# A change to a kernel

A Trainium2 kernel in raw Bass for eight cores. Each change is traced through the code before it is run; then its result is given, and at the end why.

## The inputs

The reference program's inputs, by name, type and shape, before any split over the cores:

~~~text
L0_attn_a_x: float32 [4, 512, 256]
L0_attn_a_qkv_w: float32 [16, 48]
L0_attn_a_conv_w0: float32 [8, 1, 3, 3]
L0_attn_a_conv_b0: float32 [8]
L0_attn_a_conv_w1: float32 [8, 1, 3, 3]
L0_attn_a_conv_b1: float32 [8]
L0_attn_a_proj_w: float32 [16, 16]
L0_attn_a_proj_b: float32 [16]
L0_attn_a_ln_w: float32 [16]
L0_attn_a_ln_b: float32 [16]
L0_attn_b_w_qkv: float32 [768, 256]
L0_attn_b_b_qkv: float32 [768]
L0_ffn_gate_W_packed: int32 [2048, 128]
L0_ffn_gate_scales: float32 [2048, 8]
L0_ffn_up_W_packed: int32 [2048, 128]
L0_ffn_up_scales: float32 [2048, 8]
L0_ffn_down_W_packed: int32 [256, 1024]
L0_ffn_down_scales: float32 [256, 64]
~~~

## The kernel

This version passes the check below. Parts that the changes do not touch are left out, as marked.

~~~python
from contextlib import ExitStack
import numpy as np
import concourse.bass as bass
from concourse import mybir
P = 128
CORES = 8
PAIR = 2
ROWS, D = 512, 256
RT = ROWS // P
OWN = ROWS // PAIR
QT = OWN // P
GRP = 32
OGRP = GRP // PAIR
KT = D // P
CH = 16
HCH = CH // 2
WIN = 8
HALVES = D // (WIN * CH)
WG = RT * HALVES
BLK = WIN * HCH
F = 2048
NCH = F // P
QB = 32
NH, HD = 16, 16
HG = P // HD
OW = 64
OUT = 2 * (HD + 1)
PR = 3
EPS = 1e-5
NEG = -1e30
X_EXP = 11
W_EXP = 12
I_EXP = -8
WB_EXP = 6
MAX_EXP = 8
MQK, MKQ = 2 * P, P // PAIR
C_ID = 0
C_MQK = C_ID + P
C_MKQ = C_MQK + MQK
C_COS = C_MKQ + MKQ
C_SIN = C_COS + ROWS
C_BOTH = C_SIN + ROWS
C_ALL = C_BOTH + OUT
QK_STRIP = {1: (0, 512), 0: (512, 256)}
KQ_STRIP = {0: (0, 256), 1: (256, 192), 3: (448, 64), 2: (512, 128)}
STRIPS = 640
PICKED = 4
MATRICES = ("gate", "up", "down")
QUARTERS = 4
PIECE = F // QUARTERS
PIECES = ((0, 0), (1, 0), (0, 1), (1, 1), (2, 0), (0, 2), (1, 2), (2, 1), (2, 2), (0, 3), (1, 3), (2, 3))
READY = {piece: n + 1 for n, piece in enumerate(PIECES)}
EARLY = 6
# ... lines 54 to 60 stand in the diff
a_qkv_ready a_qkv_out a_prod_dve a_prod_pool a_halved_dve a_halved_pool a_summed a_score_shifted a_exp_ready a_prob_ready a_xn_biased
a_branch_ready a_branch_t_ready a_branch_t_out a_second_t_out pb_wide_ready a_proj_ready
a_att_out a_sq_ready a_att_var a_weighted a_tok_ready a_stored0 a_stored1
gate_ready up_ready square_ready cubic_ready tanh_ready inter_ready inter_hi_ready inter_lo_ready
down_used down_finished f_done
b_weights_f32_in wb_hi_ready wb_lo_ready
b_qk_projected b_rope_sum b_rope_ready b_hi_ready b_lo_ready b_max_row_in
b_picked b_picked_out b_spilled0 b_spilled1 b_spilled2 b_spilled3 b_stacked0 b_stacked1 b_heads_set
b_v_ready b_v_out b_vhi_ready b_vlo_ready b_qk_ready b_max_taken b_max_scaled b_max_t_ready b_max_hi b_max_lo
b_max_in0 b_max_in1 b_kq_ready b_exp_ready b_phi_ready b_plo_ready b_plo_shared b_av_done
b_o_out b_o_t_ready
""".split()
LASTING = """
x_taken x_rows_in attn_b_weights_in a_back0 a_back1 codes_decoded weight_f32_ready weight_hi_ready weight_lo_ready x_out_stored
""".split() + [f"codes_in{n}" for n in range(len(PIECES))]
def program(nc, x, x_rows, a_qkv_blocks, a_shifted_blocks, a_proj_blocks, a_taps, a_conv_bias, a_proj_w, a_rows,
            b_qkv_t, b_bias_t, bv_row, ring_rows, head_picks, gate_words, gate_scale_t, up_words,
            up_scale_t, down_words, down_scale_t, consts, scratch, spill, out):
    f32, f16, bf16, i32 = mybir.dt.float32, mybir.dt.float16, mybir.dt.bfloat16, mybir.dt.int32
    ALU = mybir.AluOpType
    ACT = mybir.ActivationFunctionType
    AX = mybir.AxisListType
    ctx = ExitStack()
    with ctx:
        def sb(name, shape, dt=f32):
            return ctx.enter_context(nc.sbuf_tensor(name, shape, dt))
        s = {}
        for name in SIGNALS + LASTING:
            s[name] = ctx.enter_context(nc.semaphore(name))
        stage_signals = range(s[SIGNALS[0]].num, s[SIGNALS[-1]].num + 1)
        assert len(stage_signals) == len(SIGNALS)
        con = sb("con", [P, C_ALL])
        ident = con[:, C_ID:C_ID + P]
        cos_t = con[:, C_COS:C_COS + ROWS]
        sin_t = con[:, C_SIN:C_SIN + ROWS]
        both_parts = con[:, C_BOTH:C_BOTH + OUT]
        masks = sb("masks", [P, P + MQK + MKQ], bf16)
        eye_bf, mask_qk, mask_kq = masks[:, 0:P], masks[:, P:P + MQK], masks[:, P + MQK:P + MQK + MKQ]
        bd1 = sb("bd1", [P, 4, WIN, HCH])
        bd2 = sb("bd2", [P, 3 + 3, WIN, HCH])
        shifted = sb("shifted", [P, 3, WIN, HCH])
        bdp = sb("bdp", [P, WIN, CH])
        conv = sb("conv", [P, 2, 3, HCH])
        proj = sb("proj", [CH, CH])
        pb_wide = sb("pb_wide", [P, ROWS])
        conv_bias = sb("conv_bias", [CH, 1])
        conv_bias_wide = sb("conv_bias_wide", [CH, P])
        a_row = sb("a_row", [P, 3, CH])
        pb_, lw, lb = (a_row[:, n, :] for n in range(3))
        wb_hi = sb("wb_hi", [P, KT, 5, NH * HD], f16)
        wb_lo = sb("wb_lo", [P, KT, 5, NH * HD], f16)
        bqk = sb("bqk", [P, 2, 2, 2])
        picks = sb("picks", [P, PICKED, 2, 2, 4 * HD], f16)
        bv = sb("bv", [P, NH, HD])
        w_hi = [sb(f"w_hi{m}", [P, 2 * F], f16) for m in range(3)]
# ... lines 116 to 121 stand in the diff
        c_th = sb("c_th", [P, 1])
        c_dn = sb("c_dn", [P, 1])
        zeros = sb("zeros", [1, ROWS], f16)
        half_neg = sb("half_neg", [P, RT])
        row_memory = sb("row_memory", [P, 4 * RT * D])
        X, xn = (row_memory[:, n * RT * D:(n + 1) * RT * D].rearrange("p (j d) -> p j d", j=RT) for n in range(2))
        xh, xl = (row_memory[:, (6 + n) * ROWS:(7 + n) * ROWS].bitcast(f16).rearrange("p (k r) -> p k r", k=KT)
                  for n in range(2))
        stats = sb("stats", [P, RT, 6])
        mv = sb("mv", [P, RT, 2])
        veps = sb("veps", [P, RT])
        rstd = sb("rstd", [P, RT])
        PRODUCTS = 2 * WG * WIN * WIN * HCH
        CODES_AT = PRODUCTS
        QKV_AT = CODES_AT + 4 * F
        TEMPS_AT = QKV_AT + 2 * F
        arena = sb("arena", [P, TEMPS_AT + 3 * RT * D])
        arena_at = [0]
        def part(shape, dt=f32):
            n = int(np.prod(shape[1:]))
            size = n if dt in (f32, i32) else n // 2
            at = arena_at[0]
            arena_at[0] = at + size
            assert arena_at[0] <= TEMPS_AT + 3 * RT * D
            v = arena[0:shape[0], at:at + size]
            if dt != f32:
                v = v.bitcast(dt)
            names = "abcd"[:len(shape) - 1]
            if len(names) == 1:
                return v
            return v.rearrange(f"p ({' '.join(names)}) -> p {' '.join(names)}",
                               **{k: n for k, n in zip(names, shape[1:])})
        banks = ctx.enter_context(nc.psum_tensor("banks", [P, 8, 512], f32))
        def bank(i, n=1):
            return banks[:, i:i + n, :].rearrange("p a b -> p (a b)")
        def chain(eng, sem):
            count = [0]
            def link(ins):
                count[0] += 1
                ins.then_inc(sem, 1)
                eng.wait_ge(sem, count[0])
            return link
        def ln_gather(dve, link, tiles):
            for j in tiles:
                ins = nc.vector.bn_aggr(mv[:, j, :], stats[:, j, :])
            link(ins)
            here = slice(tiles[0], tiles[-1] + 1)
            nc.vector.tensor_scalar(veps[:, here], mv[:, here, 1], EPS, 2.0 ** (-2 * X_EXP), ALU.add, ALU.mult
                                    ).then_inc(s["var_ready"], 1)
        def ln_root(pool, tiles, n=0):
            pool.wait_ge(s["var_ready"], n + 1)
            here = slice(tiles[0], tiles[-1] + 1)
            nc.gpsimd.tensor_tensor(rstd[:, here], veps[:, here], half_neg[:, here], ALU.pow).then_inc(s["rstd_ready"], 1)
        def ln_apply(dve, src, tiles, n=0):
            dve.wait_ge(s["rstd_ready"], n + 1)
            for j in tiles:
                nc.vector.tensor_scalar(xn[:, j, :], src[:, j, :], mv[:, j, 0:1], rstd[:, j:j + 1],
                                        ALU.subtract, ALU.mult).then_inc(s["xn_ready"], 1)
        def keep_clock(o, count):
            for _ in range(count):
                nc.tensor.matmul(o, w_hi[0][:, F - P:F], w_hi[0][:, F - ROWS:F], start=True, stop=True)
        def turned_bank(n, kt):
            return bank((6, 4)[n] + kt)
        def transpose_rows(pe, columns, wait_products, parts):
            keep_clock(bank(0), wait_products)
            for n, tiles in enumerate(parts):
                for j in tiles:
                    pe.wait_ge(s["xn_ready"], j + 1)
                    for kt in range(KT):
                        ins = nc.tensor.transpose(turned_bank(n, kt)[:, j * P:(j + 1) * P], columns(xn[:, j, :], kt), ident)
                ins.then_inc(s["xt_ready"], 1)
                keep_clock(bank(0), 1)
        xna = sb("xna", [P, RT, D])
        a_back = xna
        a_stats = sb("a_stats", [P, RT, 6])
        a_mv = sb("a_mv", [P, RT, 2])
        a_veps = sb("a_veps", [P, RT])
# ... lines 199 to 252 left out
        def decode_codes(dve, link, n):
# ... lines 254 to 259 left out
            if n in VALUES_BY_POOL:
                nc.vector.tensor_scalar(sc, sc, rpow2[:, m:m + 1], None, ALU.mult)
# ... lines 262 to 264 left out
        def decode_values(eng, op, n):
# ... lines 266 to 272 left out
            for nib in range(2):
                if m < 2:
# ... lines 275 to 277 left out
                    for e in range(2):
                        if n in VALUES_BY_POOL:
                            ins = op.tensor_tensor(ov[:, e], v[:, e], g[:, e], ALU.mult)
                        else:
                            ins = op.scalar_tensor_tensor(ov[:, e], v[:, e], factor, g[:, e], ALU.mult, ALU.mult)
                else:
# ... lines 284 to 286 left out
                    if n in VALUES_BY_POOL:
                        ins = op.tensor_tensor(ov, v, g, ALU.mult)
                    else:
                        ins = op.scalar_tensor_tensor(ov, v, factor, g, ALU.mult, ALU.mult)
# ... lines 291 to 311 left out
        def products(eng, op, stage, mine, signal):
            br = stage % 2
            q, k, v = (window_view(qkv[br], br, w) for w in range(3))
            for g in mine:
# ... lines 316 to 327 left out
                op.tensor_tensor(prod[br][:, :, g].rearrange("p a (b c) -> p a b c", b=WIN), a, b, ALU.mult
# ... lines 329 to 336 left out
            p = prod[stage % 2][:, :, 2 * n:2 * n + 2]
            op.tensor_tensor(p[:, 0:HCH // 2], p[:, 0:HCH // 2], p[:, HCH // 2:], ALU.add).then_inc(s[signal], 1)
        def add_attention(dve, n):
            dve.wait_ge(s["x_rows_in"], 16)
            dve.wait_ge(s[f"a_back{n}"], 16 * QT)
            for j in range(n * QT, (n + 1) * QT):
                nc.vector.tensor_tensor(X[:, j], X[:, j], a_back[:, j], ALU.add).then_inc(s["x_taken"], 1)
        def prepare():
            with nc.Block() as block:
                @block.sync
                def _(sp):
                    def load_piece(n):
                        m, c2 = PIECES[n]
                        w, sc = ((gate_words, gate_scale_t), (up_words, up_scale_t), (down_words, down_scale_t))[m]
                        cols = slice(c2 * PIECE, (c2 + 1) * PIECE)
                        done = s[f"codes_in{n}"]
                        if m < 2:
                            sp.dma_start(words[m][:, cols], w[:, cols]).then_inc(done, 16)
                            sp.dma_start(scale[m][:, cols], sc[:, cols].unsqueeze(1).broadcast_to(
                                [D // QB, QB // 2, PIECE])).then_inc(done, 16)
                        else:
                            w_to, sc_to = codes_of(n)
                            for c in (2 * c2, 2 * c2 + 1):
                                sp.dma_start(sc_to[:, c % 2 * D:(c % 2 + 1) * D],
                                             sc[8 * c:8 * c + 8].unsqueeze(1).broadcast_to([8, QB // 2, D])
                                             ).then_inc(done, 16)
                            sp.dma_start(w_to.rearrange("p (c h) -> p c h", h=D),
                                         w.rearrange("(c p) h -> p c h", p=P)[:, 2 * c2:2 * c2 + 2]).then_inc(done, 16)
                    def attn_a(dst, src):
                        sp.dma_start(dst, src).then_inc(s["attn_a_weights_in"], 16)
                    for j in range(RT):
                        sp.dma_start(X[:, j], x[0, j * P:(j + 1) * P]).then_inc(s[f"a_x_in{j}"], 16)
                    sp.dma_start(con[:, 0:C_COS], consts[:, 0:C_COS]).then_inc(s["consts_in"], 16)
                    blocks = a_qkv_blocks.rearrange("p (b w t c) -> p b w t c", b=2, w=3, c=HCH)
                    attn_a(bd1[:, 0:3], blocks[:, 0])
                    attn_a(shifted[:].rearrange("p a b c -> p (a b c)"), a_shifted_blocks)
                    attn_a(conv[:].rearrange("p a b c -> p (a b c)"),
                           a_taps.unsqueeze(0).broadcast_to([P, 2 * 3 * HCH]))
                    attn_a(bd2[:, 0:3], blocks[:, 1])
                    attn_a(bdp[:].rearrange("p a b -> p (a b)"), a_proj_blocks)
                    attn_a(conv_bias[:], a_conv_bias)
                    attn_a(proj[:], a_proj_w)
                    attn_a(a_row[:].rearrange("p a b -> p (a b)"), a_rows.unsqueeze(0).broadcast_to([P, 3 * CH]))
                    for m, sc in enumerate((gate_scale_t, up_scale_t, down_scale_t)):
                        sp.dma_start(raw_scales[:, m, :], sc.rearrange("a (b n) -> (a b) n", n=P)
                                     ).then_inc(s["raw_scales_in"], 16)
                    for n, (m, c2) in enumerate(PIECES):
                        if m < 2 or c2 == 0:
                            load_piece(n)
                    sp.dma_start(con[:, C_COS:], consts[:, C_COS:]).then_inc(s["tables_in"], 16)
                    sp.dma_start(bqk[:].rearrange("p a b c -> p (a b c)"), b_bias_t
                                 ).then_inc(s["attn_b_weights_in"], 16)
                    sp.dma_start(picks[:].rearrange("p n w l m -> p (n w l m)"), head_picks
                                 ).then_inc(s["attn_b_weights_in"], 16)
                    sp.dma_start(bv[:].rearrange("p a b -> p (a b)"), bv_row.unsqueeze(0).broadcast_to([P, NH * HD])
                                 ).then_inc(s["attn_b_weights_in"], 16)
                    sp.wait_ge(s["a_xn_ready"], RT)
                    sp.dma_start(X, x_rows.rearrange("(j p) w -> p j w", p=P)).then_inc(s["x_rows_in"], 16)
                    sp.wait_ge(s["a_summed"], 4 * 4)
                    for n, (m, c2) in enumerate(PIECES):
                        if m == 2 and c2:
                            load_piece(n)
                    t4 = tok.rearrange("p (j c w) -> p j c w", j=RT, c=CH)
                    back = scratch.rearrange("c (q w) -> c q w", w=D)
                    for j in range(RT):
                        dst = scratch[:, j * P * CH:(j + 1) * P * CH].rearrange("c (p w) -> p c w", w=CH)
                        sp.wait_ge(s["a_tok_ready"], j + 1)
                        sp.dma_start(dst, t4[:, j]).then_inc(s[f"a_stored{j // QT}"], 16)
                    for o in range(PAIR):
                        sp.wait_ge(s[f"a_stored{o}"], 16 * QT)
                        for t in range(QT):
                            sp.dma_start(a_back[:, QT * o + t],
                                         back[t * CH // QT:(t + 1) * CH // QT, o * OGRP:(o + 1) * OGRP]
                                         ).then_inc(s[f"a_back{o}"], 16)
                    sp.wait_ge(s["x_rows_in"], 16)
                    sp.wait_ge(s["tables_in"], 16)
                    sp.wait_ge(s["attn_b_weights_in"], 16 * 3)
                @block.gpsimd
# ... lines 415 to 427 stand in the diff
                            if st == stage:
                                halve(pool, nc.gpsimd, stage, n, "a_halved_pool")
                    products_and_halves(0)
                    products_and_halves(1)
                    weight_lo(pool, 0)
                    pool.wait_ge(s["a_xt_ready"], 1)
                    xt3 = xna[:].rearrange("p j (t c) -> p (j t) c", c=CH)
                    nc.gpsimd.tensor_tensor(xt3, xt3, lb.unsqueeze(1).broadcast_to([P, RT * CH, CH]), ALU.add
                                            ).then_inc(s["a_xn_biased"], 1)
                    pool.wait_ge(s["a_prob_ready"], 1)
                    products_and_halves(2)
                    pool.wait_ge(s["a_prob_ready"], 2)
                    products_and_halves(3)
                    weight_lo(pool, 1)
                    decode_values(pool, nc.gpsimd, 2)
                    for m in range(2):
                        pool.wait_ge(s["a_att_out"], m + 1)
                        a3 = att[:, m * RT * D // 2:(m + 1) * RT * D // 2].rearrange("p (t c) -> p t c", c=CH)
                        nc.gpsimd.tensor_tensor(a3, a3, lw.unsqueeze(1).broadcast_to([P, RT * CH // 2, CH]), ALU.mult
                                                ).then_inc(s["a_weighted"], 1)
                    decode_values(pool, nc.gpsimd, EARLY - 3)
                    weight_lo(pool, 2)
                    weight_lo(pool, EARLY - 3)
                    weight_lo(pool, EARLY - 2)
                @block.scalar
                def _(act):
                    scale_a = float(HCH) ** -0.5
                    act.wait_ge(s["a_xt_ready"], 1)
                    for kt in range(KT):
                        nc.scalar.copy(xta[:, kt, :], bank(6 + kt)).then_inc(s["a_xt_out"], 1)
                    for kt in range(KT):
                        nc.scalar.copy(xtp[:, :, kt].rearrange("p a (i r) -> p a i r", r=4),
                                       bank(6 + kt).rearrange("p (i a r) -> p a i r", a=WIN, r=4)
                                       ).then_inc(s["a_xt_placed"], 1)
                    for n in range(WG):
                        br, m = divmod(n, 4)
                        act.wait_ge(s["a_qkv_ready"], n + 1)
                        nc.scalar.copy(qkv[br][:, 2 * m:2 * m + 2].rearrange("p a w b -> p (a w b)"), bank(n)
                                       ).then_inc(s["a_qkv_out"], 1)
                    weight_hi(act, 0)
                    for br in range(2):
                        act.wait_ge(s["a_score_shifted"], br + 1)
                        nc.scalar.activation(score[br][:], score[br][:], ACT.Exp, scale=scale_a
                                             ).then_inc(s["a_exp_ready"], 1)
                    for br in range(2):
                        act.wait_ge(s["a_summed"], 4 * (3 + br))
                        nc.scalar.copy(window_view(xbr[br], br), bank(2 + br).rearrange(
                            "p (g i c) -> p g i c", g=WG, c=HCH)).then_inc(s["a_branch_ready"], 1)
                        if br == 0:
                            weight_hi(act, 1)
                    act.wait_ge(s["a_branch_t_ready"], 1)
                    nc.scalar.copy(brt[0:BLK].rearrange("p a b -> p (a b)"), bank(4, 2)[0:BLK]
                                   ).then_inc(s["a_branch_t_out"], 1)
                    for m in range(2):
                        act.wait_ge(s["a_proj_ready"], m + 1)
                        h = slice(m * RT * D // 2, (m + 1) * RT * D // 2)
                        nc.scalar.activation(att2[:, h], bank(2 + m), ACT.Square).then_inc(s["a_sq_ready"], 1)
                        nc.scalar.copy(att[:, h], bank(2 + m)).then_inc(s["a_att_out"], 1)
                    weight_hi(act, 2)
                    weight_hi(act, EARLY - 3)
                    weight_hi(act, EARLY - 2)
                @block.tensor
                def _(pe):
                    pe.wait_ge(s["clock_words_set"], 1)
                    keep_clock(bank(0), 20)
                    pe.wait_ge(s["consts_in"], 16)
                    for j in range(RT):
                        pe.wait_ge(s["a_xn_ready"], j + 1)
                        for kt in range(KT):
                            ins = nc.tensor.transpose(bank(6 + kt)[:, j * P:(j + 1) * P],
                                                      xna[:, j, kt * P:(kt + 1) * P], ident)
                    ins.then_inc(s["a_xt_ready"], 1)
                    pe.wait_ge(s["conv_bias_ready"], 1)
# ... lines 501 to 506 stand in the diff
                    for j in range(RT):
                        for h in range(HALVES):
                            if j == 0:
                                pe.wait_ge(s["a_xt_out"], h + 1)
# ... lines 511 to 518 stand in the diff
                        for a in (2 * n, 2 * n + 1):
                            o = bank(4 + n)[:, (a % 2) * 4 * BLK:(a % 2 + 1) * 4 * BLK]
                            nc.tensor.matmul(o[:, 0:3 * BLK], rows[:, a, :], w2[:, 0:3 * BLK], start=True, stop=True)
                            taps = [t for t in range(3) if 0 <= a + t - 1 < WIN]
                            for t in taps:
                                ins = nc.tensor.matmul(o[:, 3 * BLK:4 * BLK], rows[:, a + t - 1, :],
                                                       w2[:, (3 + t) * BLK:(4 + t) * BLK],
                                                       start=t == taps[0], stop=t == taps[-1])
                        ins.then_inc(s["a_qkv_ready"], 1)
                    def sums(stage):
                        br = stage % 2
                        for n in range(4):
                            wait_products(pe, stage, n)
                            slices = HCH
                            for signal, mine in (("a_halved_dve", HALVED_BY_DVE), ("a_halved_pool", HALVED_BY_POOL)):
                                if (stage, n) in mine:
                                    pe.wait_ge(s[signal], mine.index((stage, n)) + 1)
                                    slices = HCH // 2
                            if n == 0 and stage < 2:
                                pe.wait_ge(s["a_qkv_out"], stage + 1)
                            o = bank(stage)[:, 2 * n * BLK:2 * (n + 1) * BLK]
                            for x_ in range(slices):
                                ins = nc.tensor.matmul(o, ident, prod[br][:, x_, 2 * n:2 * n + 2].rearrange(
                                    "p g b -> p (g b)"), start=x_ == 0, stop=stage < 2 and x_ == slices - 1)
                            if stage >= 2:
                                ins = nc.tensor.matmul(o.rearrange("p (g i c) -> p g i c", g=2, c=HCH), ident,
                                                       window_view(qkv[br], br, 3)[:, 2 * n:2 * n + 2],
                                                       start=False, stop=True)
                            ins.then_inc(s["a_summed"], 1)
                    for stage in range(4):
                        if stage >= 2:
                            keep_clock(bank(7), (12, 8)[stage - 2])
                        sums(stage)
                        if stage == 3:
                            pe.wait_ge(s["a_branch_ready"], 1)
                            for g in range(WG):
                                j, h = divmod(g, HALVES)
                                ins = nc.tensor.transpose(bank(4 + h)[0:BLK, j * P:(j + 1) * P],
                                                          xbr[0][:, g].rearrange("p a b -> p (a b)"), ident)
                            ins.then_inc(s["a_branch_t_ready"], 1)
                    pe.wait_ge(s["a_branch_ready"], 2)
                    for a in range(WIN):
                        ins = nc.tensor.matmul(bank(6, 2)[BLK:, a * P:(a + 1) * P],
                                               xbr[1][:, a].rearrange("p a b -> p (a b)"), ident,
                                               start=True, stop=True)
                    ins.then_inc(s["a_branch_t_ready"], 1)
                    pe.wait_ge(s["pb_wide_ready"], 1)
                    for m in range(2):
                        nc.tensor.matmul(bank(2 + m), ident, pb_wide[:], start=True, stop=False,
                                         skip_group_check=True)
                    pe.wait_ge(s["a_branch_t_out"], 1)
                    pe.wait_ge(s["a_second_t_out"], 1)
                    for j in range(RT):
                        for h in range(HALVES):
                            o = bank(2, 2)[:, (j * HALVES + h) * P:(j * HALVES + h + 1) * P]
                            ins = nc.tensor.matmul(o, brt[:, h, j * P:(j + 1) * P],
                                                   bdp[:].rearrange("p a b -> p (a b)"), start=False,
                                                   stop=j % 2 == 1 and h == HALVES - 1, skip_group_check=True)
                        if j % 2:
                            ins.then_inc(s["a_proj_ready"], 1)
                @block.vector
                def _(dve):
                    link = chain(dve, s["dve_chain"])
                    nc.vector.memset(w_hi[0][:, F - ROWS:F], 0.0).then_inc(s["clock_words_set"], 1)
                    for j in range(RT):
                        dve.wait_ge(s[f"a_x_in{j}"], 16)
                        ins = nc.vector.bn_stats(a_stats[:, j, :], X[:, j, :])
                    link(ins)
                    for j in range(RT):
                        ins = nc.vector.bn_aggr(a_mv[:, j, :], a_stats[:, j, :])
                    link(ins)
                    nc.vector.tensor_scalar(a_veps[:], a_mv[:, :, 1], EPS, None, ALU.add
                                            ).then_inc(s["a_var_ready"], 1)
                    dve.wait_ge(s["a_rstd_ready"], 1)
                    for j in range(RT):
                        nc.vector.tensor_scalar(xna[:, j, :], X[:, j, :], a_mv[:, j, 0:1],
                                                a_rstd[:, j:j + 1], ALU.subtract, ALU.mult
                                                ).then_inc(s["a_xn_ready"], 1)
                    dve.wait_ge(s["attn_a_weights_in"], 16 * 8)
                    for tap in range(3):
                        taps = [conv[:, br, tap, :].unsqueeze(1).broadcast_to([P, WIN, HCH]) for br in range(2)]
                        nc.vector.tensor_tensor(bd2[:, 3 + tap], bd2[:, 2], taps[1], ALU.mult)
                        ins = nc.vector.tensor_tensor(shifted[:, tap], shifted[:, tap], taps[0], ALU.mult)
                    link(ins)
                    nc.vector.tensor_copy(conv_bias_wide[:], conv_bias[:].broadcast_to([CH, P])
                                          ).then_inc(s["conv_bias_ready"], 1)
                    link(nc.vector.tensor_tensor(bd1[:, 3], shifted[:, 0], shifted[:, 1], ALU.add))
                    nc.vector.tensor_tensor(bd1[:, 3], bd1[:, 3], shifted[:, 2], ALU.add
                                            ).then_inc(s["blocks_ready"], 1)
# ... lines 608 to 613 stand in the diff
                    for rows, w, mean in ((bdp[:], WIN, centre[:]),
                                          (pb_.unsqueeze(1), 1, centre[:, 0:1])):
                        n = rows.shape[0]
                        link(nc.vector.tensor_reduce(mean, rows, AX.X, ALU.add))
                        link(nc.vector.tensor_scalar(mean, mean, -1.0 / CH, None, ALU.mult))
                        link(nc.vector.tensor_tensor(rows, rows, mean.unsqueeze(2).broadcast_to([n, w, CH]), ALU.add))
                    nc.vector.tensor_copy(pb_wide[:].rearrange("p (t c) -> p t c", c=CH),
# ... lines 621 to 627 stand in the diff
                    link(nc.vector.tensor_scalar(rpow2[:], rpow2[:], 2.0 ** (W_EXP + 14), None, ALU.mult))
                    decode(dve, link, 0)
                    def softmax(br):
                        s64 = score[br][:].rearrange("p g i j -> p (g i) j")
                        S = bank(br).rearrange("p (w j) -> p w j", j=WIN)
                        dve.wait_ge(s["a_summed"], 4 * (br + 1))
                        link(nc.vector.tensor_reduce(smx[:], S, AX.X, ALU.max))
                        nc.vector.tensor_tensor(s64, S, smx[:].unsqueeze(2).broadcast_to([P, WG * WIN, WIN]),
                                                ALU.subtract).then_inc(s["a_score_shifted"], 1)
                    def probabilities(br):
                        s64 = score[br][:].rearrange("p g i j -> p (g i) j")
                        r = rsum[br][:].rearrange("p g i -> p (g i)")
                        dve.wait_ge(s["a_exp_ready"], br + 1)
                        link(nc.vector.tensor_reduce(r, s64, AX.X, ALU.add))
                        link(nc.vector.reciprocal(r, r))
                        nc.vector.tensor_tensor(s64, s64, r.unsqueeze(2).broadcast_to([P, WG * WIN, WIN]), ALU.mult
                                                ).then_inc(s["a_prob_ready"], 1)
                        dve.wait_ge(s["a_prob_ready"], br + 1)
                    def halves(stage):
                        for st, n in HALVED_BY_DVE:
                            if st == stage:
                                halve(dve, nc.vector, stage, n, "a_halved_dve")
                    def products_and_halves(stage):
                        products(dve, nc.vector, stage, BY_DVE, "a_prod_dve")
                        halves(stage)
                    products_and_halves(0)
                    products(dve, nc.vector, 1, BY_DVE, "a_prod_dve")
                    softmax(0)
                    halves(1)
                    probabilities(0)
                    products_and_halves(2)
                    softmax(1)
                    decode_codes(dve, link, 1)
                    probabilities(1)
                    products_and_halves(3)
                    decode_values(dve, nc.vector, 1)
                    decode_codes(dve, link, 2)
                    link(nc.vector.tensor_copy(masks[:], con[:, C_ID:C_ID + P + MQK + MKQ]))
                    back = 2.0 ** -(X_EXP + W_EXP)
                    link(nc.vector.tensor_scalar(c_th[:], pow2[:, 0:1], 0.7978845608028654 * back, None, ALU.mult))
                    link(nc.vector.tensor_scalar(c_sq[:], pow2[:, 0:1], 0.044715 ** 0.5 * back, None, ALU.mult))
                    link(nc.vector.tensor_tensor(c_dn[:], pow2[:, 0:1], pow2[:, 1:2], ALU.mult))
                    link(nc.vector.tensor_scalar(c_dn[:], c_dn[:], pow2[:, 2:3], 2.0 ** -(W_EXP + I_EXP),
                                                 ALU.mult, ALU.mult))
                    dve.wait_ge(s["attn_b_weights_in"], 16 * 3)
                    link(nc.vector.tensor_scalar(bqk[:], bqk[:], 2.0 ** (X_EXP + WB_EXP), None, ALU.mult))
                    TH = RT * CH // 2
                    full = [P, TH, CH]
                    def half_of(t, m):
                        return t[:, m * RT * D // 2:(m + 1) * RT * D // 2].rearrange("p (t c) -> p t c", c=CH)
                    dve.wait_ge(s["a_branch_t_ready"], 2)
                    o = brt[BLK:].rearrange("p f (i a r) -> p f a i r", a=WIN, r=4)
                    for m in range(2):
                        for f in range(HALVES):
                            ins = nc.vector.tensor_copy(o[:, f, 4 * m:4 * m + 4], bank(6 + m)[BLK:].rearrange(
                                "p (a f i r) -> p f a i r", f=2, i=16, r=4)[:, f])
                    ins.then_inc(s["a_second_t_out"], 1)
                    decode_codes(dve, link, EARLY - 3)
                    for m in range(2):
                        h = slice(m * TH, (m + 1) * TH)
                        dve.wait_ge(s["a_sq_ready"], m + 1)
                        nc.vector.tensor_reduce(v16[:, h], half_of(att2, m), AX.X, ALU.add).then_inc(s["a_att_var"], 1)
                    dve.wait_ge(s["a_att_var"], 2)
                    link(nc.vector.tensor_scalar(v16[:], v16[:], 1.0 / CH, EPS, ALU.mult, ALU.add))
                    link(nc.vector.tensor_scalar(r16[:].bitcast(i32), v16[:].bitcast(i32), -0.5, float(0x5F3759DF),
                                                 ALU.mult, ALU.add))
                    for _ in range(3):
                        link(nc.vector.scalar_tensor_tensor(t16[:], r16[:], -0.5, r16[:], ALU.mult, ALU.mult))
                        link(nc.vector.tensor_tensor(t16[:], t16[:], v16[:], ALU.mult))
                        link(nc.vector.scalar_tensor_tensor(r16[:], t16[:], 1.5, r16[:], ALU.add, ALU.mult))
                    dve.wait_ge(s["a_xn_biased"], 1)
                    for m in range(2):
                        h = slice(m * TH, (m + 1) * TH)
                        dve.wait_ge(s["a_weighted"], m + 1)
                        link(nc.vector.tensor_tensor(half_of(att, m), half_of(att, m),
                                                     r16[:, h].unsqueeze(2).broadcast_to(full), ALU.mult))
                        for j in range(m * RT // 2, (m + 1) * RT // 2):
# ... lines 705 to 717 left out
        def feed_forward(last):
# ... lines 719 to 726 left out
            with nc.Block() as block:
# ... lines 728 to 854 left out
                def _(dve):
                    link = chain(dve, s["dve_chain"])
                    for n, these in enumerate(parts):
                        if not last:
                            if n:
                                add_attention(dve, n)
                            for j in these:
                                dve.wait_ge(s["x_taken"], j + 1)
                                ins = nc.vector.bn_stats(stats[:, j, :], X[:, j, :])
                            link(ins)
                        ln_gather(dve, link, these)
                    for n, these in enumerate(parts):
                        ln_apply(dve, X, these, n)
# ... lines 868 to 875 left out
                    def cubic(i):
# ... lines 877 to 879 left out
                        nc.vector.scalar_tensor_tensor(cub[i % 2], sq[i % 2], 1.0, gate_bank(i), ALU.add, ALU.mult
                                                       ).then_inc(s["cubic_ready"], 1)
                    for i in range(NST):
# ... lines 883 to 887 left out
                        if not last and 0 <= i - 1 - WB_AT < WB_PIECES:
                            n = i - 1 - WB_AT
                            dve.wait_ge(s["wb_hi_ready"], n + 1)
                            nc.vector.scalar_tensor_tensor(wb_piece(wb_parts[1], n), wb_piece(wb32, n), 2.0 ** WB_EXP,
                                                           wb_piece(wb_parts[0], n), ALU.mult, ALU.subtract
                                                           ).then_inc(s["wb_lo_ready"], 1)
                        dve.wait_ge(s["tanh_ready"], i + 1)
                        link(nc.vector.scalar_tensor_tensor(gl[i % 2], th[i % 2], 1.0, gate_bank(i),
                                                            ALU.add, ALU.mult))
# ... lines 897 to 899 left out
                        nc.vector.scalar_tensor_tensor(inter[i % R], gl[i % 2],
                                                       0.5 * 2.0 ** (I_EXP - 2 * (X_EXP + W_EXP)),
                                                       up_bank(i), ALU.mult, ALU.mult
# ... lines 903 to 909 left out
                    for j in range(tiles):
                        dve.wait_ge(s["down_finished"], j // per_bank + 1)
                        nc.vector.scalar_tensor_tensor((xn if last else X)[:, j], down_tile(j), c_dn[:, 0:1], X[:, j],
                                                       ALU.mult, ALU.add).then_inc(s["f_done"], 1)
                        if not last and j:
                            dve.wait_ge(s["f_done"], j)
                            nc.vector.bn_stats(stats[:, j - 1, :], X[:, j - 1, :])
                    if not last:
                        dve.wait_ge(s["f_done"], RT)
                        link(nc.vector.bn_stats(stats[:, RT - 1, :], X[:, RT - 1, :]))
# ... lines 920 to 965 left out
        def attention_b():
            with nc.Block() as block:
# ... lines 968 to 1094 left out
                def _(pe):
# ... lines 1096 to 1148 left out
                    def max_turn(q):
# ... lines 1150 to 1152 left out
                        nc.tensor.transpose(max_bank(q)[0:2 * QT, 0:P],
                                            nmax[:, 2 * QT * q:2 * QT * (q + 1)], ident
# ... lines 1155 to 1228 left out
                def _(dve):
                    link = chain(dve, s["dve_chain"])
                    ln_gather(dve, link, range(RT))
                    ln_apply(dve, X, range(RT))
# ... lines 1233 to 1237 left out
                    def rope(t):
                        g, which = turn_of(t)
                        w = wide(which)
                        for swap, (dst, table) in enumerate(((qf, cos_t), (rsin, sin_t))):
# ... lines 1242 to 1246 left out
                            nc.vector.scalar_tensor_tensor(o, src, bqk[:, which, swap, g:g + 1], tab,
                                                           ALU.add, ALU.mult).then_inc(s["b_rope_sum"], 1)
# ... lines 1249 to 1251 left out
                    def values_out():
                        dve.wait_ge(s["b_v_ready"], 1)
                        for j in range(RT):
                            ins = nc.vector.scalar_tensor_tensor(
                                vf[:, j],
                                bank(6 + j // 2)[:, (j % 2) * D:(j % 2 + 1) * D].rearrange(
                                    "p (n c) -> p n c", c=HD), 2.0 ** -(X_EXP + WB_EXP), bv[:], ALU.mult, ALU.add)
# ... lines 1259 to 1262 left out
                    def maxima(n):
                        for k, (t, (o, w)) in enumerate(QK_STRIP.items()):
                            dve.wait_ge(s["b_qk_ready"], QT * n + k + 1)
                            nc.vector.tensor_reduce(nmax[:, QT * n + t:QT * n + t + 1],
                                                    bank(score_base(n), ring)[:, o:o + w], AX.X, ALU.max,
                                                    negate=True).then_inc(s["b_max_taken"], 1)
                        if n % 2:
                            m = nmax[:, QT * (n - 1):QT * (n + 1)]
                            dve.wait_ge(s["b_max_taken"], QT * (n + 1))
                            nc.vector.tensor_scalar(m, m, 2.0 ** -MAX_EXP, None, ALU.mult
# ... lines 1273 to 1279 left out
                    def rows_out(h):
# ... lines 1281 to 1283 left out
                        link(nc.vector.tensor_tensor(osc[:], T[:, :, :, 0:HD],
                                                     rec[:].unsqueeze(3).broadcast_to([P, QT, NH // 2, HD]), ALU.mult))
                        xo = X[:, 0:QT, h * P:(h + 1) * P].rearrange("p j (n c) -> p j n c", c=HD)
# ... lines 1287 to 1308 left out
                    for j in range(QT):
                        ins = nc.vector.bn_stats(stats[:, j, :], X[:, j, :])
# ... lines 1311 to 1375 left out
    both = np.stack([bias[:, :, 0:2], np.roll(bias[:, :, 0:2], HD // 2, -1)])
# ... lines 1377 to 1385 left out
    for core in range(CORES):
# ... lines 1387 to 1406 left out
~~~

## The check

Each version is built for the chip and then run in the instruction-level simulator with its race detector on. The run must end, and the outputs must be finite and agree with the reference within bounds. A version can fail by a data race, a semaphore race, a deadlock, NaN or inf, wrong values, a read of memory that it has not written, or a refusal by the build. The simulator fills memory that was never written with NaN and refuses most reads of bytes that still belong to an earlier tile.

## Change 1, to the kernel above

~~~diff
--- before.py
+++ after.py
@@ -54,7 +54,7 @@
 SIGNALS = """
 consts_in tables_in attn_a_weights_in
 constants_set clock_words_set blocks_ready conv_bias_ready conv_bias_projected conv_bias_taken
-raw_scales_in scale_max_ready scale_max_all
+raw_scales_in scale_max_ready scale_max_turned scale_max_spread scale_max_all scale_max_taken
 var_ready rstd_ready xn_ready xt_ready xt_evacuated xt_lo_ready
 dve_chain pool_chain
 a_x_in0 a_x_in1 a_x_in2 a_x_in3 a_var_ready a_rstd_ready a_xn_ready a_xt_ready a_xt_out a_xt_placed
@@ -116,6 +116,9 @@
         w_lo = [sb(f"w_lo{m}", [P, 2 * F], f16) for m in range(3)]
         smax = sb("smax", [P, 3])
         gmax = sb("gmax", [P, 3])
+        smax_own = sb("smax_own", [3, 1])
+        smax_diag = sb("smax_diag", [3, 3])
+        ones = sb("ones", [3, P])
         pow2 = sb("pow2", [P, 3])
         rpow2 = sb("rpow2", [P, 3])
         c_sq = sb("c_sq", [P, 1])
@@ -415,13 +418,11 @@
                 def _(pool):
                     nc.gpsimd.memset(half_neg[:], -0.5).then_inc(s["constants_set"], 1)
                     nc.gpsimd.memset(zeros[:], 0.0).then_inc(s["constants_set"], 1)
-                    pool.wait_ge(s["constants_set"], 2)
+                    nc.gpsimd.memset(ones[:], 1.0).then_inc(s["constants_set"], 1)
+                    pool.wait_ge(s["constants_set"], 3)
                     pool.wait_ge(s["a_var_ready"], 1)
                     nc.gpsimd.tensor_tensor(a_rstd[:], a_veps[:], half_neg[:, 0:RT], ALU.pow
                                             ).then_inc(s["a_rstd_ready"], 1)
-                    pool.wait_ge(s["scale_max_ready"], 1)
-                    nc.gpsimd.partition_all_reduce(gmax[:], smax[:], P, bass.bass_isa.ReduceOp.max
-                                                   ).then_inc(s["scale_max_all"], 1)
                     def products_and_halves(stage):
                         products(pool, nc.gpsimd, stage, BY_POOL, "a_prod_pool")
                         for st, n in HALVED_BY_POOL:
@@ -501,6 +502,8 @@
                     pe.wait_ge(s["attn_a_weights_in"], 16 * 8)
                     nc.tensor.matmul(bank(5)[:, 0:CH], conv_bias_wide[:], proj[:], start=True, stop=True
                                      ).then_inc(s["conv_bias_projected"], 1)
+                    pe.wait_ge(s["scale_max_ready"], 1)
+                    nc.tensor.transpose(bank(4)[0:3, 0:P], smax[:], ident).then_inc(s["scale_max_turned"], 1)
                     keep_clock(bank(0), 2)
                     pe.wait_ge(s["blocks_ready"], 1)
                     w1 = bd1[:].rearrange("p w t c -> p (w t c)")
@@ -511,8 +514,14 @@
                             ins = nc.tensor.matmul(bank(j)[:, h * 4 * BLK:(h + 1) * 4 * BLK],
                                                    xta[:, h, j * P:(j + 1) * P], w1, start=True, stop=True)
                         ins.then_inc(s["a_qkv_ready"], 1)
+                        if j == 1:
+                            pe.wait_ge(s["constants_set"], 3)
+                            pe.wait_ge(s["scale_max_spread"], 1)
+                            nc.tensor.matmul(bank(4)[:, P:P + 3], ones[:], smax_diag[:], start=True, stop=True
+                                             ).then_inc(s["scale_max_all"], 1)
                     pe.wait_ge(s["a_xt_placed"], KT)
                     pe.wait_ge(s["conv_bias_taken"], 1)
+                    pe.wait_ge(s["scale_max_taken"], 1)
                     w2 = bd2[:].rearrange("p w t c -> p (w t c)")
                     rows = xtp.rearrange("p a h r -> p a (h r)")
                     for n in range(4):
@@ -608,6 +617,10 @@
                     dve.wait_ge(s["raw_scales_in"], 16 * 3)
                     nc.vector.tensor_reduce(smax[:], raw_scales[:], AX.X, ALU.max, apply_absolute_value=True
                                             ).then_inc(s["scale_max_ready"], 1)
+                    dve.wait_ge(s["scale_max_turned"], 1)
+                    link(nc.vector.tensor_reduce(smax_own[:], bank(4)[0:3, 0:P], AX.X, ALU.max))
+                    nc.vector.tensor_scalar(smax_diag[:], ident[0:3, 0:3], smax_own[:, 0:1], None, ALU.mult
+                                            ).then_inc(s["scale_max_spread"], 1)
                     dve.wait_ge(s["conv_bias_projected"], 1)
                     nc.vector.tensor_tensor(pb_, pb_, bank(5)[:, 0:CH], ALU.add).then_inc(s["conv_bias_taken"], 1)
                     dve.wait_ge(s["conv_bias_taken"], 1)
@@ -621,7 +634,9 @@
                                           pb_.unsqueeze(1).broadcast_to([P, ROWS // CH, CH])
                                           ).then_inc(s["pb_wide_ready"], 1)
                     dve.wait_ge(s["scale_max_all"], 1)
-                    link(nc.vector.tensor_scalar(gmax[:], gmax[:], 1e-30, None, ALU.max))
+                    nc.vector.tensor_scalar(gmax[:], bank(4)[:, P:P + 3], 1e-30, None, ALU.max
+                                            ).then_inc(s["scale_max_taken"], 1)
+                    dve.wait_ge(s["scale_max_taken"], 1)
                     link(nc.vector.tensor_scalar(pow2[:].bitcast(i32), gmax[:].bitcast(i32), 0x7F800000, None,
                                                  ALU.bitwise_and))
                     link(nc.vector.reciprocal(rpow2[:], pow2[:]))
~~~

### Trace

1. Diff in order.
 - SIGNALS: gains `scale_max_turned`, `scale_max_spread`, `scale_max_taken`.
 - SBUF: adds `smax_own` [3,1], `smax_diag` [3,3], `ones` [3,128], all f32.
 - Pool: adds `memset(ones)` as a third `constants_set` increment, waits for 3, and drops the `scale_max_ready` wait with `partition_all_reduce`.
 - PE: after the `bank(5)` matmul, waits for `scale_max_ready` and transposes `smax` into `bank(4)[0:3, 0:P]`.
 - PE: in the `j` loop at `j == 1`, waits for `constants_set` 3 and `scale_max_spread`, then a matmul into `bank(4)[:, P:P+3]`; after the loop, waits for `scale_max_taken`.
 - DVE: reduces bank 4 to `smax_own`, builds `smax_diag`.
 - DVE: `gmax` is now read out of bank 4, with `scale_max_taken`.

2. Semaphores. `stage_signals` is taken from the first and last names, and the assertion compares its length with `len(SIGNALS)`. Names inserted in the middle keep the range contiguous. Each new name has one incrementing instruction: transpose, `smax_diag`, `gmax`. Each is awaited at 1. The printed name lists stay below the 256 on the core, of which some are reserved.

3. Space. The three tensors ask for 4, 12 and 512 bytes per partition. Growth is about half a KiB, and the total cannot be formed because allocations are left out.

4. Do the shapes compute the maximum? The transpose takes `smax[:]`, [128,3], as stationary and `ident`, [128,128], as moving. The output is [3,128], f32 into f32 PSUM. `tensor_reduce(smax_own[:], bank(4)[0:3, 0:P], AX.X, ALU.max)` gives row m the maximum over 128 partitions of column m; this is a free-axis reduction, legal for VectorE. `smax_diag` is `ident[0:3,0:3]` times a per-partition scalar: rows (m0,0,0), (0,m1,0), (0,0,m2). The matmul has lhsT `ones` [3,128] and rhs [3,3], so K = 3 and out[p,n] = sum over k of 1·diag[k,n] = m_n on all 128 partitions. That equals the removed all-reduce. All operands start at partition 0, and the 3 output columns stay in one bank (columns 128 to 130).

5. Can rounding on the PE spoil the value? Each sum has one nonzero product with 1.0 and two zeros; the values are finite because `smax` is a maximum of absolute weight scales. The transpose likewise moves values through an identity. `pow2` then keeps only the exponent bits. The fault would need inexact products by one in fp32, which nothing printed indicates.

6. Who writes `ident` before DVE reads it? DVE prints no `consts_in` wait ahead of this point. However, `smax_diag` follows `dve.wait_ge(s["scale_max_turned"], 1)`, and that increment sits on a PE transpose issued after `pe.wait_ge(s["consts_in"], 16)`. The con load of columns 0:C_COS therefore precedes by a chain of waits. The later `tables_in` load writes columns from C_COS on, disjoint from `ident`.

7. Is `smax_own` read stale? The Trainium skill's Vector engine page says the DRAIN does not make a same-engine read-after-write safe. Here `link(...)` increments `dve_chain` and waits for the count before `tensor_scalar` reads `smax_own[:, 0:1]`. `gmax` has the same need: `scale_max_taken` is incremented by its writer and awaited at 1 before the bitwise AND reads it.

8. Bank 4 accesses in time order.
 - PE transpose writes [0:3, 0:128].
 - DVE reads those after `scale_max_turned`.
 - PE matmul writes columns 128:131 after `scale_max_spread`, which follows the linked reduction, so the DVE read has completed.
 - DVE reads after `scale_max_all`.
 - PE's `for n in range(4)` with n = 0 writes `bank(4)`, after `pe.wait_ge(s["scale_max_taken"], 1)`.
 The PSUM page warns that two engines in one bank and quadrant collide even at different addresses, so columns alone would not suffice; the semaphores separate each pair. Could other traffic be in bank 4 then? The j loop uses banks 0 to 3, ACT reads 6 and 7 and then `bank(n)`, reaching bank 4 only after `a_qkv_ready` 5. DVE's other early read is bank 5. No overlap.

9. Accumulation bits. The second matmul has `start=True`, clearing bank 4's bits; nothing in it was mid-accumulation. Later n = 0 matmuls begin their own groups with `start=True` as well.

10. Do the waits form a cycle? DVE increments `conv_bias_ready`, then `blocks_ready`, then waits `raw_scales_in` 48 from sync, which needs no compute, then increments `scale_max_ready`. PE needs `conv_bias_ready` and the weight DMAs before `bank(5)`, then `scale_max_ready`; DVE does not wait on PE before giving it. DVE then waits for `scale_max_turned`, the very next PE instruction. PE goes on: `blocks_ready` done, `a_xt_out` 1 and 2 from ACT, which waits only `a_xt_ready`. At j = 1 it needs `scale_max_spread`, which DVE gives right after the turn. DVE then needs `conv_bias_projected` (already issued before the transpose) and later `scale_max_all`. PE after j = 3 needs `a_xt_placed`, `conv_bias_taken` and `scale_max_taken`; DVE reaches the last after work with no PE wait beyond `scale_max_all`. No cycle.

11. `ones` and `constants_set`. Three Pool memsets give 1 each; PE waits for 3, so all three have completed, `ones` among them, in any completion order. Pool's own wait moved from 2 to 3 and still covers `half_neg` before `ALU.pow`.

12. What went with Pool's removed `scale_max_ready` wait? It ordered Pool's later work behind DVE's read of `raw_scales`, whose placement is left out and could alias products. Would Pool now overwrite it early? `products` loads from `qkv`, filled by ACT copies after `a_qkv_ready`; PE's first such increment now follows its own `scale_max_ready` wait. Pool cannot multiply qkv that PE has not yet produced; the exact product wait is in left-out lines. The removed all-reduce was also `gmax`'s writer; the new writer is the DVE `tensor_scalar`, covering all [128,3].

13. Operand rules: `gmax` takes one PSUM input and an immediate, writing SBUF; Pool touches no PSUM.

14. Forecast. Nothing fails in the printed lines. The riskiest new access is bank 4 being shared by PE and DVE across transpose, broadcast and the later qkv matmuls; it is closed by `pe.wait_ge(s["scale_max_taken"], 1)` before that loop, together with `scale_max_spread`. Remaining doubt lies in left-out lines around aliasing. The version is expected to pass.

Verdict before the run: it passes the check (chance of passing: 90 in 100).

### Result

The version passed the check. It also gave the right result on a Trainium2 chip.

## Why change 1 passed

A near version failed with a data race:

~~~text
PsumBankConflict: PSUM bank conflict (core 0): PE WRITE(banks) and the earlier DVE READ(banks) both use PSUM bank 5, partitions 0-31, and nothing orders them: the earlier instruction is DVE instruction #27 and engine PE is only synchronized with DVE instructions through #26.
Prior Instruction I-558 : DVE TensorTensor wait:S[conv_bias_projected]>=1 out=[dt.float32@a_row_set:[[48, 128], [1, 16]]] in=[dt.float32@a_row_set:[[48, 128], [1, 16]], dt.float32@banks_set+2560:[[4096, 128], [1, 16]]] op=AluOpType.add  update:S[conv_bias_taken]++1
[cut]
~~~

From that version to this one:

~~~diff
--- before.py
+++ after.py
@@ -504,5 +504,5 @@
                                      ).then_inc(s["conv_bias_projected"], 1)
                     pe.wait_ge(s["scale_max_ready"], 1)
-                    nc.tensor.transpose(bank(5)[0:3, P:2 * P], smax[:], ident).then_inc(s["scale_max_turned"], 1)
+                    nc.tensor.transpose(bank(4)[0:3, 0:P], smax[:], ident).then_inc(s["scale_max_turned"], 1)
                     keep_clock(bank(0), 2)
                     pe.wait_ge(s["blocks_ready"], 1)
@@ -518,5 +518,5 @@
                             pe.wait_ge(s["constants_set"], 3)
                             pe.wait_ge(s["scale_max_spread"], 1)
-                            nc.tensor.matmul(bank(5)[:, 2 * P:2 * P + 3], ones[:], smax_diag[:], start=True, stop=True
+                            nc.tensor.matmul(bank(4)[:, P:P + 3], ones[:], smax_diag[:], start=True, stop=True
                                              ).then_inc(s["scale_max_all"], 1)
                     pe.wait_ge(s["a_xt_placed"], KT)
@@ -619,5 +619,5 @@
                                             ).then_inc(s["scale_max_ready"], 1)
                     dve.wait_ge(s["scale_max_turned"], 1)
-                    link(nc.vector.tensor_reduce(smax_own[:], bank(5)[0:3, P:2 * P], AX.X, ALU.max))
+                    link(nc.vector.tensor_reduce(smax_own[:], bank(4)[0:3, 0:P], AX.X, ALU.max))
                     nc.vector.tensor_scalar(smax_diag[:], ident[0:3, 0:3], smax_own[:, 0:1], None, ALU.mult
                                             ).then_inc(s["scale_max_spread"], 1)
@@ -635,5 +635,5 @@
                                           ).then_inc(s["pb_wide_ready"], 1)
                     dve.wait_ge(s["scale_max_all"], 1)
-                    nc.vector.tensor_scalar(gmax[:], bank(5)[:, 2 * P:2 * P + 3], 1e-30, None, ALU.max
+                    nc.vector.tensor_scalar(gmax[:], bank(4)[:, P:P + 3], 1e-30, None, ALU.max
                                             ).then_inc(s["scale_max_taken"], 1)
                     dve.wait_ge(s["scale_max_taken"], 1)
~~~

The change could most easily have broken in PSUM, where PE and DVE now share a bank for the scale maximum. The skill's PSUM page says two engines on one bank and quadrant at once collide even at different columns, so each pair needs an order, not merely separate columns.

In bank 4 each handover has one. The transpose increments `scale_max_turned` before DVE's `tensor_reduce`. That reduce is linked before `smax_diag` raises `scale_max_spread`, which PE awaits before the `ones` matmul. `scale_max_all` precedes the `gmax` read, and `pe.wait_ge(s["scale_max_taken"], 1)` precedes the n = 0 writes of `bank(4 + n)`.

The near version used bank 5, which DVE also reads in `nc.vector.tensor_tensor(pb_, pb_, bank(5)[:, 0:CH], ALU.add)`, the instruction the message names (update `conv_bias_taken`). That read stands after `smax_diag` in DVE order, so `scale_max_spread` cannot cover it; PE was synchronized only through #26. PE awaits `conv_bias_taken` only after the `j` loop. Counted from the opening `memset`, DVE instruction #26 is the `smax_diag` write, which raises `scale_max_spread`, and #27 is this read. The conflicting PE write is therefore the `ones` matmul at `j == 1`, the only PE write to bank 5 between the waits for `scale_max_spread` and `conv_bias_taken`. In bank 4 no such DVE read lies between, and bank 5's next printed PE write follows the `conv_bias_taken` wait.

The trace in hindsight. The forecast was right. Step 8 decided it: it pairs each PE and DVE access of bank 4 with a semaphore and places DVE's other early read in bank 5, the very separation the near version lacked. Step 12 rested on left-out lines for the exact product wait and the placement of `raw_scales`; step 3 could form no space total. Step 5 stopped at the absence of anything printed against exact products by one. The pass in the simulator settles these for that run, and the correct result on the chip answers step 5 there.

To carry over. When a cross-engine handover is put into a PSUM bank, list every other engine's access to that bank and quadrant, and check that what is awaited before each access, directly or through a chain of waits, is raised by the last of those accesses in that engine's order or by a later compute instruction or drain of that engine (not by a trailing nop or a DMA), leaving out those that themselves wait for that access.
